# A change to a kernel

A Trainium2 kernel in raw Bass. Each change is traced through the code before it is run; then its result is given, and at the end why.

## The inputs

From the reference program:

~~~python
kernel_name = 'mk_adj_seq_d2_adj_r2_354db5'
~~~

The reference program's inputs, by name, type and shape:

~~~text
x: float32 [16, 512, 128]
adj: int32 [16, 512, 512]
L0_gnn_W1: float32 [128, 128]
L0_gnn_a1: float32 [256, 1]
L0_gnn_W2: float32 [128, 128]
L0_gnn_a2: float32 [256, 1]
L0_gnn_w_ff1: float32 [128, 512]
L0_gnn_b_ff1: float32 [512]
L0_gnn_w_ff2: float32 [512, 128]
L0_gnn_b_ff2: float32 [128]
L0_gnn_g_ln1: float32 [128]
L0_gnn_b_ln1: float32 [128]
L0_gnn_g_ln2: float32 [128]
L0_gnn_b_ln2: float32 [128]
L1_gnn_Wq: float32 [128, 128]
L1_gnn_bq: float32 [128]
L1_gnn_Wk: float32 [128, 128]
L1_gnn_bk: float32 [128]
L1_gnn_Wv: float32 [4, 128, 128]
L1_gnn_bv: float32 [4, 128]
L1_gnn_Wo: float32 [128, 128]
L1_gnn_bo: float32 [128]
L1_gnn_W1: float32 [128, 512]
L1_gnn_b1: float32 [512]
L1_gnn_W2: float32 [512, 128]
L1_gnn_b2: float32 [128]
L1_gnn_g1: float32 [128]
L1_gnn_beta1: float32 [128]
L1_gnn_g2: float32 [128]
L1_gnn_beta2: float32 [128]
~~~

## The kernel

This version passes the check below. Parts that the changes do not touch are left out, as marked.

~~~python
from contextlib import ExitStack
import concourse.bass as bass
from concourse import mybir
F32 = mybir.dt.float32
BF16 = mybir.dt.bfloat16
I32 = mybir.dt.int32
I8 = mybir.dt.int8
ALU = mybir.AluOpType
ACT = mybir.ActivationFunctionType
AX = mybir.AxisListType
P = 128
HEADS = 8
# ... lines 13 to 19 left out
        self.B, self.N, self.D = x.shape
        self.C = self.N // P
        self.F = ff
        self.FC = ff // P
        self.R = rel
        self.DH = self.D // HEADS
        assert self.D == P and self.N == 512 and self.F == 512 and self.DH == 16
def settle(eng, w):
    eng.sem_inc(w["settled"], 1)
class Preparation:
    def __init__(self, nc, z, w, io, keep, sb, banks, lent):
        def sem(name):
            return keep.enter_context(nc.semaphore("prep_" + name))
        D, R = z.D, z.R
# ... lines 34 to 43 left out
        self.turned, self.copied, self.mult, self.wcat_ready = sem("turned"), sem("copied"), sem("mult"), sem("wcat_ready")
# ... lines 45 to 81 left out
    def scalar(self, act):
        D, banks = self.z.D, self.banks
# ... lines 84 to 87 left out
        act.copy(self.raw1_t[:, :], banks[0][:, 0:D]).then_inc(self.copied, 1)
        act.copy(self.raw2_t[:, :], banks[1][:, 0:D]).then_inc(self.copied, 1)
        act.copy(self.right[:, 0:D], self.raw2[:, :]).then_inc(self.copied, 1)
        act.wait_ge(self.mult, 1)
        act.copy(self.right[:, D:D + 2], banks[2][:, 0:2]).then_inc(self.copied, 1)
        act.wait_ge(self.mult, 2)
        act.copy(self.w["wcat"][:, :], banks[3][:, 0:D + 4]).then_inc(self.wcat_ready, 1)
        act.wait_ge(self.consts_made, 2)
    def tensor(self, pe):
        D, banks, ident = self.z.D, self.banks, self.w["ident"]
# ... lines 98 to 102 left out
        pe.matmul(banks[2][:, 0:2], self.raw2_t[:, :], self.a2[:, :], start=True, stop=True).then_inc(self.mult, 1)
        pe.wait_ge(self.copied, 4)
        pe.matmul(banks[3][:, 0:D + 4], self.raw1_t[:, :], self.right[:, :], start=True, stop=True).then_inc(self.mult, 1)
# ... lines 106 to 109 left out
        D, R, w = self.z.D, self.z.R, self.w
# ... lines 111 to 133 left out
class FirstQueries:
    def __init__(self, z, w, xs, scratch, shared, sem):
        self.z, self.w, self.xs, self.scratch, self.sem = z, w, xs, scratch, sem
        H, N, C, D, R6 = HEADS, z.N, z.C, z.D, 6 * z.DH
# ... lines 138 to 145 left out
        self.parts = [take(3 * N // 2).bitcast(BF16).rearrange("p (t n) -> p t n", t=3) for _ in range(2)]
        self.rest = [take(N) for _ in range(2)]
        assert at[0] <= (z.B - 1) * C * (D + 4)
        self.o = take(C * D).rearrange("p (c d) -> p c d", c=C)
    def own_x(self, act, bank):
        act.copy(self.x_own[:, :, :], self.xs[:, 0, :, :]).then_inc(self.sem("x_own"), 1)
        act.wait_ge(self.sem("x_done"), 1)
        act.copy(self.x_t[:, :], bank).then_inc(self.sem("misc_read"), 1)
    def first_part(self, act, bank, n):
        act.wait_ge(self.sem("qk"[n] + "_done"), 1)
        act.activation(self.parts[n][:, 0, :], bank, ACT.Identity,
                       bias=self.w["b" + "qk"[n]][:, :]).then_inc(self.sem(f"part0_ready{n}"), 1)
    def second_part(self, act, n):
        act.wait_ge(self.sem("misc_read"), n + 2)
        act.copy(self.parts[n][:, 1, :], self.rest[n][:, :]).then_inc(self.sem(f"part1_ready{n}"), 1)
    def remainder(self, dve, bank, n):
        dve.wait_ge(self.sem("qk"[n] + "_done"), 1)
        dve.wait_ge(self.sem(f"part0_ready{n}"), 1)
        dve.scalar_tensor_tensor(out=self.rest[n][:, :], in0=bank, scalar=self.w["b" + "qk"[n]][:, :],
                                 in1=self.parts[n][:, 0, :], op0=ALU.add, op1=ALU.subtract).then_inc(self.sem("misc_read"), 1)
    def third_part(self, pool, n):
        pool.wait_ge(self.sem(f"part1_ready{n}"), 1)
        pool.tensor_tensor(self.parts[n][:, 2, :], self.rest[n][:, :], self.parts[n][:, 1, :],
                           ALU.subtract).then_inc(self.sem(f"part2_ready{n}"), 1)
# ... lines 170 to 177 left out
    def move(self, sp):
        for n in range(2):
            for t in range(3):
                sp.wait_ge(self.sem(f"part{t}_ready{n}"), 1)
                sp.dma_start(self.scratch[0, n, t].rearrange("d h i -> h d i"),
                             self.parts[n][:, t, :]).then_inc(self.sem(f"parts_out{n}"), 16)
        for n in range(2):
            sp.wait_ge(self.sem(f"parts_out{n}"), 48)
            for lo, hi, src in stack_moves(self.z, self.scratch[0, n], n):
                sp.dma_start((self.q_stack0, self.k_stack0)[n][lo:hi, :, :], src).then_inc(self.sem("stacked"), 16)
def stack_moves(z, src, n):
    T, DH, H, N = 3 * z.DH, z.DH, HEADS, z.N
# ... lines 190 to 193 left out
    return [(0, T, src[0:1].to_broadcast([3, DH, H, N])),
            (T, T + 2 * DH, src[1:2].to_broadcast([2, DH, H, N])),
            (T + 2 * DH, T + 3 * DH, src[2])]
def graph_layer(nc, z, w, io, xs, codes, spread, shared, first_qk, keep):
    with ExitStack() as ctx:
        def sb(name, shape, dt=F32):
            return ctx.enter_context(nc.sbuf_tensor("a_" + name, shape, dt))
        def ps(name, shape, dt=F32):
            return ctx.enter_context(nc.psum_tensor("a_" + name, shape, dt))
        def sem(name):
            return keep.enter_context(nc.semaphore("a_" + name))
        B, N, D, C, FC = z.B, z.N, z.D, z.C, z.FC
# ... lines 206 to 209 left out
        xw = shared[:, :].rearrange("p (b c d) -> p b c d", b=B, c=C)
        s1_own = sb("s1_own", [P, C, 1])
        s2_own = sb("s2_own", [P, C])
# ... lines 213 to 221 left out
        total = [sb(f"total{k}", [P, C]) for k in range(2)]
        inv = [sb(f"inv{k}", [P, C]) for k in range(2)]
        y = [sb(f"y{k}", [P, C, D]) for k in range(2)]
        stats = [sb(f"stats{k}", [P, C, 6]) for k in range(2)]
# ... lines 226 to 232 stand in the diff
        sq_dump = sb("sq_dump", [P, C, N], BF16)
        pair = ps("pair", [P, 2, 512])
        turn = ps("turn", [P, 512])
        row = [ps(f"row{k}", [P, 512]) for k in range(2)]
# ... lines 237 to 245 left out
        xw_done, xw_ready, s1_ready, s2_ready = sem("xw_done"), sem("xw_ready"), sem("s1_ready"), sem("s2_ready")
# ... lines 247 to 250 left out
        max_ready = [sem(f"max_ready{k}") for k in range(2)]
        leak_ready = [sem(f"leak_ready{k}") for k in range(2)]
        score_ready = [sem(f"score_ready{k}") for k in range(2)]
# ... lines 254 to 256 left out
        hw_done, hw_ready = sem("hw_done"), sem("hw_ready")
        round2_done = sem("round2_done")
        summed = [sem(f"summed{k}") for k in range(2)]
        stats_ready = [sem(f"stats_ready{k}") for k in range(2)]
# ... lines 261 to 269 stand in the diff
        ff_done = sem("ff_done")
        lent = [hid[:, 2 * k:2 * k + 2, :].rearrange("p f n -> p (f n)") for k in range(2)] + [
            y[k][:, :, :].rearrange("p c d -> p (c d)").bitcast(BF16) for k in range(2)]
        prep = Preparation(nc, z, w, io, keep, sb, mid + row, lent)
        ctx.enter_context(nc.allow_non_contiguous_dma(reason="a few hundred values, once"))
        block = ctx.enter_context(nc.Block())
        def steps(eng, step):
# ... lines 277 to 280 left out
            with eng.Fori(4, B - 1) as t:
                step(t, True, True, True, True, True)
            for t in range(B - 1, B + 3):
                step(t, t < B, t - 1 < B, t - 2 < B, True, False)
        def encode(eng, b, chunks):
            eng.wait_ge(adj_loaded, 16 * b + 16)
            eng.wait_ge(code_turned, b)
            settle(eng, w)
# ... lines 289 to 292 left out
        @block.sync
        def _(sp):
            def load(t):
                sp.wait_ge(x_turned, t)
                settle(sp, w)
                sp.dma_start(x_in[:, :, :], io["x"][t, :, :].rearrange("(p c) d -> p c d", c=C)).then_inc(x_loaded, 16)
                sp.wait_ge(code_ready, C * t)
                settle(sp, w)
                sp.dma_start(adj_in[:, :, :], io["adj"][t, :, :].rearrange("(p c) j -> p c j", c=C)).then_inc(adj_loaded, 16)
                sp.dma_start(xs[:, t, :, :], io["x"][t, :, :].rearrange("(p c) d -> p c d", c=C)).then_inc(xs_loaded, 16)
            load(0)
            load(1)
            prep.sync(sp)
            with sp.Fori(2, B) as t:
                load(t)
            first_qk.move(sp)
        @block.tensor
        def _(pe):
# ... lines 311 to 324 left out
            def turn_codes(b):
                pe.wait_ge(code_ready, C * b + C)
                if isinstance(b, int) and b < 2:
                    pe.wait_ge(xw_ready, b)
# ... lines 329 to 389 left out
            def step(t, begin, first, second, feed, more):
                last = isinstance(t, int) and t == B + 2
# ... lines 392 to 395 left out
                if last:
                    pe.wait_ge(hw_ready, B)
# ... lines 398 to 407 left out
                if begin:
# ... lines 409 to 412 left out
                if last:
# ... lines 414 to 416 left out
                if second:
                    if not begin:
                        pe.wait_ge(summed[0], t - 2)
                    round_two(t - 2)
                if begin:
                    spread_row(0, t)
                if first:
                    if begin:
                        pe.wait_ge(xw_ready, t + 1)
# ... lines 426 to 428 left out
        @block.scalar
        def _(act):
            def step(t, begin, first, second, feed, more):
                last = isinstance(t, int) and t == B + 2
                if last:
                    act.wait_ge(norm_ready[1], 1)
                    first_qk.own_x(act, bank0)
                if begin:
                    act.wait_ge(x_turned, t + 1)
                    act.wait_ge(xw_done, t)
                    act.copy(x_t[:, :], turn[:, :]).then_inc(x_t_ready, 1)
                if feed:
                    act.wait_ge(h_turned, t - 2)
                    act.wait_ge(mid_done, FC * (t - 3))
                    act.copy(h_t[:, :], out[:, :]).then_inc(h_t_ready, 1)
                if begin:
                    act.wait_ge(code_turned, t + 1)
                    act.copy(codes[:, t, :, :], code_ps[:, :, :]).then_inc(codes_kept, 1)
                if last:
# ... lines 448 to 451 left out
                if last:
                    first_qk.second_part(act, 0)
                if begin:
# ... lines 455 to 457 left out
                    act.copy(s1_own[:, :, :].rearrange("p (a c) o -> p a c o", a=2),
                             both.rearrange("p a (c d) -> p a c d", c=2)[:, :, :, D + 3:D + 4]).then_inc(s1_ready, 1)
                    act.copy(xw[:, t, :, :].rearrange("p (a c) d -> p a (c d)", a=2), both).then_inc(xw_ready, 1)
                if feed:
                    hidden(t - 3, 2)
                if second:
# ... lines 464 to 466 left out
                if second:
# ... lines 468 to 470 left out
                    for c in range(C):
                        mm = act.activation(hw_n[:, c, :], hw[:, c, 0:D], ACT.Copy, scale=inv[1][:, c:c + 1])
# ... lines 473 to 475 left out
                if begin:
                    act.wait_ge(codes_kept, t + 1)
                    act.wait_ge(flag_ready, t)
                    act.activation(sq_dump[:, :, :], codes[:, t, :, :], ACT.Square, bias=w["minus_half"][:, :],
                                   accum_out=spread[:, bass.ds(t, 1)]).then_inc(flag_ready, 1)
                if last:
                    first_qk.first_part(act, bank0, 1)
# ... lines 483 to 489 stand in the diff
                    act.wait_ge(hw_done, t)
                    if not (isinstance(t, int) and t == 1):
# ... lines 492 to 502 stand in the diff
                act.activation(hid[:, f, :], mid[f % 2][:, :], ACT.Relu, bias=w["bff1"][0][:, f:f + 1]).then_inc(hid_ready, 1)
            def exps(k, b, chunks):
                act.wait_ge(max_ready[k], b + 1)
                act.wait_ge(inv_ready[k], b)
                for c in chunks:
                    act.wait_ge(score_ready[k], C * b + c + 1)
                    act.activation(att[k][:, c, :], att[k][:, c, :], ACT.Exp, bias=neg_max[k][:, c:c + 1],
                                   accum_out=total[k][:, c:c + 1]).then_inc(exp_ready[k], 1)
            def rstds(k, b):
                act.wait_ge(mv_ready[k], C * b + C)
                act.activation(lnv[k][:, :], mv[k][:, :, 1], ACT.Ln, bias=w["eps"][:, :]).then_inc(ln_done[k], 1)
                act.wait_ge(ln_done[k], b + 1)
                if k == 0:
# ... lines 516 to 522 stand in the diff
        @block.vector
        def _(dve):
            def reach(k, b):
                dve.wait_ge(row_ready[k], b + 1)
                dve.wait_ge(edge_ready, b + 1)
                if k == 0:
                    dve.wait_ge(hw_done, b)
                    dve.wait_ge(s2_ready, b + 1)
# ... lines 531 to 533 left out
                settle(dve, w)
                for c in range(C):
                    dve.tensor_tensor_reduce(att[k][:, c, :], row[k][:, :], no_edge[:, c, :], 1.0, LOWEST,
                                             ALU.add, ALU.max, top[k][:, c:c + 1]).then_inc(masked[k], 1)
            def negate(k, b, s2):
                dve.wait_ge(masked[k], C * b + C)
                dve.scalar_tensor_tensor(out=neg_top[k][:, :], in0=top[k][:, :], scalar=-1.0, in1=s2,
                                         op0=ALU.mult, op1=ALU.subtract).then_inc(negated[k], 1)
                dve.wait_ge(negated[k], b + 1)
                dve.scalar_tensor_tensor(out=neg_max[k][:, :], in0=neg_top[k][:, :], scalar=LEAK, in1=neg_top[k][:, :],
                                         op0=ALU.mult, op1=ALU.min).then_inc(max_ready[k], 1)
            def combine(k, b, s2):
                for c in range(C):
                    dve.wait_ge(leak_ready[k], C * b + c + 1)
                    dve.scalar_tensor_tensor(out=att[k][:, c, :], in0=att[k][:, c, :], scalar=s2[:, c:c + 1],
                                             in1=leaked[k][:, c, :], op0=ALU.add, op1=ALU.max).then_inc(score_ready[k], 1)
# ... lines 550 to 553 left out
            def scale_rows(b):
                dve.wait_ge(inv_ready[0], b + 1)
                dve.wait_ge(hw_done, b)
                for c in range(C):
                    mm = dve.tensor_scalar(xw_n[:, c, :], xw[:, b, c, 0:D + 2], inv[0][:, c:c + 1], None, ALU.mult)
                mm.then_inc(scaled[0], 1)
            def norm_stats(k, b):
                dve.wait_ge(summed[k], b + 1)
# ... lines 562 to 568 stand in the diff
                for c in range(C):
                    dve.bn_aggr(mv[k][:, c, :], stats[k][:, c, :]).then_inc(mv_ready[k], 1)
            def norm_finish(b):
                dve.wait_ge(mv_ready[0], C * b + C)
                for c in range(C):
                    dve.scalar_tensor_tensor(out=y[0][:, c, :], in0=y[0][:, c, :], scalar=mv[0][:, c, 0:1],
                                             in1=w["ln"][:, 0, :], op0=ALU.subtract, op1=ALU.mult).then_inc(centred[0], 1)
                dve.wait_ge(rstd_ready[0], b + 1)
                dve.wait_ge(centred[0], C * b + C)
                dve.wait_ge(h_turned, b)
                dve.wait_ge(summed[1], b)
                for c in range(C):
# ... lines 581 to 591 stand in the diff
                if isinstance(t, int) and t == B + 2:
                    first_qk.remainder(dve, bank0, 0)
                    first_qk.remainder(dve, bank0, 1)
                if second:
# ... lines 596 to 607 stand in the diff
                    combine(1, t - 2, hw[:, :, D])
                if first:
                    reach(0, t - 1)
                    negate(0, t - 1, s2_own[:, :])
                if second:
                    invert(1, t - 2)
                if first:
# ... lines 615 to 621 stand in the diff
                if first:
                    invert(0, t - 1)
                    scale_rows(t - 1)
# ... lines 625 to 631 stand in the diff
                    dve.wait_ge(norm_ready[0], t - 2)
                    dve.tensor_tensor(y[0][:, :, :], turn[:, :].rearrange("p (c d) -> p c d", c=C), xs[:, t - 2, :, :],
                                      ALU.add).then_inc(summed[0], 1)
                    norm_stats(0, t - 2)
# ... lines 636 to 640 left out
        @block.gpsimd
        def _(pool):
            def leak(k, b, s2):
                for c in range(C):
                    pool.wait_ge(masked[k], C * b + c + 1)
                    if not (isinstance(b, int) and b == 0):
                        pool.wait_ge(score_ready[k], C * (b - 1) + c + 1)
                    settle(pool, w)
                    pool.tensor_scalar(leaked[k][:, c, :], att[k][:, c, :], s2[:, c:c + 1], LEAK,
                                       ALU.add, ALU.mult).then_inc(leak_ready[k], 1)
            def norm_apply(b):
                gain = w["ln"][:, 2, :].unsqueeze(1).to_broadcast([P, C, D])
# ... lines 653 to 660 stand in the diff
                if begin and isinstance(t, int) and t == 0:
                    encode(pool, 0, range(C // 2, C))
                if second:
                    leak(1, t - 2, hw[:, :, D])
                if first:
                    leak(0, t - 1, s2_own)
                if more:
                    encode(pool, t + 1, range(C // 2, C))
                if isinstance(t, int) and t == B + 2:
                    first_qk.third_part(pool, 0)
                    first_qk.third_part(pool, 1)
                if feed:
                    norm_apply(t - 3)
            prep.gpsimd(pool)
            steps(pool, step)
def attention(nc, block, z, w, xs, codes, spread, scratch, first_qk, sem, keep):
    with ExitStack() as ctx:
        def sb(name, shape, dt=F32):
            return ctx.enter_context(nc.sbuf_tensor("b_" + name, shape, dt))
        def ps(name, shape, dt=F32):
            return ctx.enter_context(nc.psum_tensor("b_" + name, shape, dt))
        B, N, D, C, H, DH, R = z.B, z.N, z.D, z.C, HEADS, z.DH, z.R
        G, GH = 2, HEADS // 2
        S = G * C
# ... lines 685 to 706 left out
        mv = sb("mv", [P, C, 2])
        lnv = sb("lnv", [P, C])
        rstd = sb("rstd", [P, C])
        shift = sb("shift", [P, C])
# ... lines 711 to 718 left out
        consts = keep.enter_context(nc.semaphore("b_consts"))
        flag_step = keep.enter_context(nc.semaphore("b_flag_step"))
        flag_turned = keep.enter_context(nc.semaphore("b_flag_turned"))
        flagged = keep.enter_context(nc.semaphore("b_flagged"))
# ... lines 723 to 731 left out
        def live(b):
            return not isinstance(b, int) or 0 <= b < B
# ... lines 734 to 767 left out
        def _(sp):
            def run(path, rels):
                def load_stacks(b, par):
                    past(sp, sem("score_ready1"), S * (b - 1))
                    settle(sp, w)
                    for n in range(2):
                        sp.wait_ge(sem(f"parts_out{n}"), 48 * (b + 1))
                        for lo, hi, src in stack_moves(z, scratch[par, n], n):
                            sp.dma_start((q_stack, k_stack)[n][par][lo:hi, :, :], src).then_inc(sem("stacked"), 16)
                def load_tops(t, b, par, g):
                    sp.wait_ge(sem("misc_read"), reads_before(path, t, f"top{g}") + 1)
                    for n in range(2):
                        dst = q_stack[par][K + n:K + n + 1, GH * g:GH * (g + 1), :].rearrange("o h i -> o (h i)")
                        sp.dma_start(dst, top_t[g][n * GH * C:(n + 1) * GH * C, :]).then_inc(sem(f"tops_in{g}"), 16)
                def store_parts(b, par, n):
                    past(sp, sem("stacked"), 96 * (b - 1))
                    settle(sp, w)
                    for t in range(3):
                        sp.wait_ge(sem(f"part{t}_ready{n}"), b + 1)
                        sp.dma_start(scratch[par, n, t].rearrange("d h i -> h d i"),
                                     parts[n][:, t, :]).then_inc(sem(f"parts_out{n}"), 16)
                def turn(b, par):
                    if live(b + 1) and not (isinstance(b, int) and b == -1):
                        load_stacks(b + 1, (par + 1) % 2)
                    if live(b):
                        load_tops(b, b, par, 1)
                    if live(b + 1):
                        load_tops(b, b + 1, (par + 1) % 2, 0)
                    if live(b + 2):
                        store_parts(b + 2, par, 0)
                        store_parts(b + 2, par, 1)
                turns(sp, turn)
                for n in range(2):
                    sp.wait_ge(sem(f"parts_out{n}"), 48 * B)
            both_paths(sp, run)
        @block.tensor
        def _(pe):
# ... lines 805 to 914 left out
        def _(act):
            def run(path, rels):
                NR = len(rels)
                def exps(b, s, u):
# ... lines 919 to 923 left out
                    act.activation(prob[s % 2][:, 2 * u:2 * u + 2, :], score[u][:, :, :], ACT.Exp,
                                   scale=float(DH) ** -0.5).then_inc(sem("exp_ready"), 1)
# ... lines 926 to 940 left out
                def item(t, par, name, by):
# ... lines 942 to 952 left out
                    elif name in ("q", "k"):
                        n = "qk".index(name)
                        act.wait_ge(sem(f"parts_out{n}"), 48 * b)
                        act.activation(parts[n][:, 0, :], misc[:, :], ACT.Identity,
                                       bias=w["b" + name][:, :]).then_inc(sem(f"part0_ready{n}"), 1)
                    elif name[0] == "v" and path == 0:
                        past(act, sem("picked_used"), NR * S * (b - 1))
                        vpar, half = (par + by) % 2, int(name[1])
                        for k in range(2):
# ... lines 962 to 964 left out
                            last = act.copy(dval[vpar][:, c, :, 0:DH], src[:, 1, :, :])
# ... lines 966 to 979 left out
                        act.wait_ge(sem("gained"), b)
# ... lines 981 to 991 left out
                        act.wait_ge(sem("centred"), C * b)
                        act.activation(rstd[:, :], lnv[:, :], ACT.Exp, scale=-0.5).then_inc(sem("rstd_ready"), 1)
                def centre(b, chunks):
                    if live(b):
                        act.wait_ge(sem("shift_ready"), b + 1)
                        for c in chunks:
                            act.activation(y[:, c, :], y[:, c, :], ACT.Identity, bias=shift[:, c:c + 1],
                                           scale=rstd[:, c:c + 1]).then_inc(sem("centred"), 1)
# ... lines 1000 to 1029 left out
        def _(dve):
# ... lines 1031 to 1035 left out
            def run(path, rels):
# ... lines 1037 to 1066 left out
                def masks(b, par):
# ... lines 1068 to 1076 left out
                    for rel, code in enumerate(rels):
                        if code is not None:
                            dve.tensor_scalar(mask[rel][:, :, :], codes[:, b, :, :], code, None, ALU.is_equal)
                        else:
# ... lines 1081 to 1083 left out
                            dve.scalar_tensor_tensor(out=mask[rel][:, :, :].rearrange("p c n -> p (c n)"),
                                                     in0=codes[:, b, :, :].rearrange("p c n -> p (c n)"), scalar=float(R - 1),
                                                     in1=mask[rel][:, :, :].rearrange("p c n -> p (c n)"),
                                                     op0=ALU.is_gt, op1=ALU.add).then_inc(sem("mask_ready"), 1)
                    dve.wait_ge(sem("mask_ready"), b + 1)
                def item(t, name, by):
# ... lines 1090 to 1100 left out
                    elif name in ("o0", "o1"):
# ... lines 1102 to 1107 left out
                        dve.tensor_tensor(dst, src[:, :, :, 0:DH], inv[g][:, :, :].unsqueeze(3).to_broadcast([P, C, GH, DH]),
                                          ALU.mult).then_inc(sem("misc_read"), 1)
                    else:
                        dve.wait_ge(sem("gained"), b)
                        dve.tensor_tensor(y[:, :, :], misc[:, :].rearrange("p (c d) -> p c d", c=C), xs[:, b, :, :],
                                          ALU.add).then_inc(sem("misc_read"), 1)
                def norm_stats(t):
                    b = t - 1
                    if live(b):
# ... lines 1117 to 1119 left out
                        dve.wait_ge(sem("shift_ready"), b)
                        dve.wait_ge(sem("stats_ready"), C * b + C)
                        settle(dve, w)
                        for c in range(C):
                            dve.bn_aggr(mv[:, c, :], stats[:, c, :]).then_inc(sem("mv_ready"), 1)
                def shifts(b):
                    if live(b):
                        dve.wait_ge(sem("rstd_ready"), b + 1)
                        dve.wait_ge(sem("centred"), C * b)
                        dve.scalar_tensor_tensor(out=shift[:, :], in0=mv[:, :, 0], scalar=-1.0, in1=rstd[:, :],
                                                 op0=ALU.mult, op1=ALU.mult).then_inc(sem("shift_ready"), 1)
# ... lines 1131 to 1160 left out
        @block.gpsimd
        def _(pool):
# ... lines 1163 to 1170 left out
            def run(path, rels):
                NR = len(rels)
                def pick(b, par, s):
# ... lines 1174 to 1176 left out
                    for rel in range(NR):
# ... lines 1178 to 1180 left out
                        for hh in range(POOL_HEADS):
                            pool.wait_ge(sem("exp_ready"), 2 * (S * b + s) + hh // 2 + 1)
                            pool.tensor_tensor(picked[(NR * s + rel) % 2][:, hh, :], prob[s % 2][:, hh, :], m[:, s % C, :],
                                               ALU.mult).then_inc(sem("picked_pool"), 1)
                def third_part(b, n):
                    if live(b):
                        pool.wait_ge(sem(f"part1_ready{n}"), b + 1)
                        pool.tensor_tensor(parts[n][:, 2, :], rest[n][:, :], parts[n][:, 1, :],
                                           ALU.subtract).then_inc(sem(f"part2_ready{n}"), 1)
                def norm_gain(b):
                    if live(b):
                        pool.wait_ge(sem("centred"), C * b + C)
                        settle(pool, w)
                        gain = w["ln"][:, 4, :].unsqueeze(1).to_broadcast([P, C, D])
                        pool.tensor_tensor(xs[:, b, :, :], y[:, :, :], gain, ALU.mult).then_inc(sem("gained"), 1)
                def norm_bias(b):
                    if live(b):
                        pool.wait_ge(sem("gained"), b + 1)
                        settle(pool, w)
                        bias = w["ln"][:, 5, :].unsqueeze(1).to_broadcast([P, C, D])
                        pool.tensor_tensor(xs[:, b, :, :], xs[:, b, :, :], bias, ALU.add).then_inc(sem("normed"), 1)
                def turn(b, par):
                    for s in range(S):
# ... lines 1204 to 1208 left out
                        if s == 1 or isinstance(b, int) and b == B and s == 7:
# ... lines 1210 to 1212 left out
        return sem("normed")
def feed_forward(nc, block, z, w, xs, attended, out, keep):
    with ExitStack() as ctx:
        def sb(name, shape, dt=F32):
            return ctx.enter_context(nc.sbuf_tensor("c_" + name, shape, dt))
        def ps(name, shape, dt=F32):
            return ctx.enter_context(nc.psum_tensor("c_" + name, shape, dt))
        def sem(name):
            return keep.enter_context(nc.semaphore("c_" + name))
        ROUNDS = 3
        ROOT_GUESS = float(0x5F3759DF)
        B, N, D, C, FC = z.B, z.N, z.D, z.C, z.FC
# ... lines 1225 to 1227 left out
        y = sb("y", [P, C, D])
        res = sb("res", [P, C, D])
        stats = sb("stats", [P, C, 6])
        mv = sb("mv", [P, C, 2])
# ... lines 1232 to 1238 stand in the diff
        own, turned, x_t_ready = sem("own"), sem("turned"), sem("x_t_ready")
# ... lines 1240 to 1247 stand in the diff
            with eng.Fori(2, B) as t:
                step(t, True, True)
            step(B, False, True)
        @block.sync
        def _(sp):
            def store(b):
                sp.wait_ge(normed, b + 1)
                settle(sp, w)
                sp.dma_start(out[b, :, :].rearrange("(p c) d -> p c d", c=C), res[:, :, :]).then_inc(stored, 16)
            store(0)
            with sp.Fori(1, B) as b:
                store(b)
            sp.wait_ge(stored, 16 * B)
        @block.tensor
        def _(pe):
            def step(t, first, second):
                if first:
                    pe.wait_ge(own, t + 1)
                    pe.wait_ge(x_t_ready, t)
                    for c in range(C):
                        mm = pe.transpose(turn[:, c * P:(c + 1) * P], x_own[:, c, :], w["ident"][:, :])
                    mm.then_inc(turned, 1)
                if second:
                    pe.wait_ge(summed, t - 1)
                    for c in range(C):
                        at = down[:, c * D:(c + 1) * D]
                        pe.matmul(at, w["ones3"][:, :], w["bias3"][:, 2 * D:3 * D], start=True, stop=False)
                        for f in range(FC):
                            if c == 0:
                                pe.wait_ge(hid_ready[f], t)
                            mm = pe.matmul(at, hid[:, f, c * P:(c + 1) * P], w["wff2"][1][:, f, :],
                                           start=False, stop=(f == FC - 1))
                    mm.then_inc(down_done, 1)
                if first:
                    pe.wait_ge(x_t_ready, t + 1)
                    for f in range(FC):
                        pe.wait_ge(hid_ready[f], t)
                        pe.matmul(mid[f][:, :], w["wff1"][1][:, f * P:(f + 1) * P], x_t[:, :],
                                  start=True, stop=True).then_inc(mid_done[f], 1)
            steps(pe, step)
        @block.scalar
        def _(act):
            def step(t, first, second):
                if first:
                    act.wait_ge(turned, t + 1)
                    act.wait_ge(mid_done[FC - 1], t)
                    act.copy(x_t[:, :], turn[:, :]).then_inc(x_t_ready, 1)
                    act.wait_ge(down_done, t)
# ... lines 1296 to 1306 stand in the diff
            def inverse_root(b):
                each = 2 + 3 * ROUNDS
                n = [0]
                def then(ins):
                    n[0] += 1
                    ins.then_inc(root_step, 1)
                    dve.wait_ge(root_step, each * b + n[0])
                then(dve.tensor_scalar(var[:, :], mv[:, :, 1], LN_EPS, None, ALU.add))
                then(dve.tensor_scalar(rstd[:, :].bitcast(I32), var[:, :].bitcast(I32), -0.5, ROOT_GUESS, ALU.mult, ALU.add))
                for _ in range(ROUNDS):
                    then(dve.tensor_tensor(square[:, :], rstd[:, :], rstd[:, :], ALU.mult))
                    then(dve.scalar_tensor_tensor(out=square[:, :], in0=square[:, :], scalar=-0.5, in1=var[:, :],
                                                  op0=ALU.mult, op1=ALU.mult))
                    then(dve.scalar_tensor_tensor(out=rstd[:, :], in0=square[:, :], scalar=1.5, in1=rstd[:, :],
                                                  op0=ALU.add, op1=ALU.mult))
            def take(t):
                dve.wait_ge(attended, t + 1)
                dve.wait_ge(turned, t)
                dve.tensor_copy(x_own[:, :, :], xs[:, t, :, :]).then_inc(own, 1)
            def step(t, first, second):
# ... lines 1327 to 1348 stand in the diff
            step(1, True, True)
            with dve.Fori(2, B - 1) as t:
                take(t + 1)
# ... lines 1352 to 1375 stand in the diff
            return till.enter_context(nc.sbuf_tensor(name, shape, dt))
        xs = sb("xs", [P, z.B, z.C, z.D])
        codes = sb("codes", [P, z.B, z.C, z.N], I8)
        spread = sb("spread", [P, z.B])
        w = {
            "settled": keep.enter_context(nc.semaphore("settled")),
            "ident": sb("ident", [P, P]), "ident_b": sb("ident_b", [P, P], BF16),
            "bff1": [sb(f"bff1_{k}", [P, z.FC]) for k in range(2)],
            "wq": sb("wq", [P, z.D]), "wk": sb("wk", [P, z.D]), "wo": sb("wo", [P, z.D]),
            "bq": sb("bq", [P, 1]), "bk": sb("bk", [P, 1]),
            "wv": sb("wv", [P, z.R, z.D]),
            "bias3": sb("bias3", [3, 3 * z.D + z.R * z.D], BF16), "ones3": sb("ones3", [3, P], BF16),
            "ln": sb("ln", [P, 8, z.D]),
            "eps": sb("eps", [P, 1]), "minus_half": sb("minus_half", [P, 1]),
        }
        shared = sb("shared", [P, z.B * z.C * (z.D + 4)])
        scratch = nc.dram_tensor("scratch", [2, 2, 3, z.DH, HEADS, z.N], BF16, kind="Internal").ap()
        made = {}
        def sem(name):
            if name not in made:
                made[name] = keep.enter_context(nc.semaphore("b_" + name))
            return made[name]
        first_qk = FirstQueries(z, w, xs, scratch, shared, sem)
        w["wff1"], w["wff2"] = [None, sb("wff1_1", [P, z.F])], [None, sb("wff2_1", [P, z.FC, z.D])]
        with ExitStack() as first:
# ... lines 1401 to 1409 stand in the diff
    from concourse.bass_utils import run_bass_kernel_spmd
    nc = bacc.Bacc("TRN2", target_bir_lowering=False, num_devices=1)
    arrays, io = {}, {}
    for name in INPUTS:
        a = np.ascontiguousarray(inputs[name])
        arrays["in_" + name] = a
        io[name] = nc.dram_tensor("in_" + name, a.shape, mybir.dt.from_np(a.dtype), kind="ExternalInput").ap()
    out = nc.dram_tensor("out", inputs["x"].shape, F32, kind="ExternalOutput").ap()
    build(nc, io, out)
    r = run_bass_kernel_spmd(nc, [arrays], core_ids=[0])
    return r.results[0]["out"]
~~~

## The check

Each version is built for the chip and then run in the instruction-level simulator with its race detector on. The run must end, and the outputs must be finite and agree with the reference within bounds. A version can fail by a data race, a semaphore race, a deadlock, NaN or inf, wrong values, a read of memory that it has not written, or a refusal by the build. The simulator fills memory that was never written with NaN and refuses most reads of bytes that still belong to an earlier tile.

## Change 1, to the kernel above

~~~diff
--- before.py
+++ after.py
@@ -226,7 +226,7 @@
         mv = [sb(f"mv{k}", [P, C, 2]) for k in range(2)]
         lnv = [sb(f"lnv{k}", [P, C]) for k in range(2)]
         rstd = [sb(f"rstd{k}", [P, C]) for k in range(2)]
-        shift = [sb(f"shift{k}", [P, C]) for k in range(2)]
+        shift = sb("shift", [P, C])
         h = sb("h", [P, C, D])
         h_t = sb("h_t", [P, N])
         hid = sb("hid", [P, FC, N])
@@ -261,9 +261,9 @@
         mv_ready = [sem(f"mv_ready{k}") for k in range(2)]
         ln_done = [sem(f"ln_done{k}") for k in range(2)]
         rstd_ready = [sem(f"rstd_ready{k}") for k in range(2)]
-        shift_ready = [sem(f"shift_ready{k}") for k in range(2)]
+        shift_ready = sem("shift_ready")
         centred = [sem(f"centred{k}") for k in range(2)]
-        gained = [sem(f"gained{k}") for k in range(2)]
+        gained = sem("gained")
         norm_ready = [sem(f"norm_ready{k}") for k in range(2)]
         h_turned, h_t_ready = sem("h_turned"), sem("h_t_ready")
         mid_done, hid_ready = sem("mid_done"), sem("hid_ready")
@@ -483,7 +483,7 @@
                     first_qk.second_part(act, 1)
                 if feed:
                     rstds(1, t - 3)
-                    centre(1, t - 3)
+                    centre(t - 3)
                 if second:
                     rstds(0, t - 2)
                 if first:
@@ -492,11 +492,17 @@
                         act.wait_ge(scaled[1], t - 1)
                     act.copy(hw[:, :, :].rearrange("p (a c) d -> p a (c d)", a=2),
                              pair[:, :, 0:2 * (D + 2)]).then_inc(hw_ready, 1)
-            def centre(k, b):
-                act.wait_ge(shift_ready[k], b + 1)
+                if begin:
+                    act.wait_ge(xw_ready, t + 1)
+                    act.wait_ge(max_ready[0], t)
+                    act.wait_ge(score_ready[0], C * t)
+                    act.wait_ge(leak_ready[0], C * t)
+                    act.copy(s2_own[:, :], xw[:, t, :, D + 2]).then_inc(s2_ready, 1)
+            def centre(b):
+                act.wait_ge(shift_ready, b + 1)
                 for c in range(C):
-                    act.activation(y[k][:, c, :], y[k][:, c, :], ACT.Identity, bias=shift[k][:, c:c + 1],
-                                   scale=rstd[k][:, c:c + 1]).then_inc(centred[k], 1)
+                    act.activation(y[1][:, c, :], y[1][:, c, :], ACT.Identity, bias=shift[:, c:c + 1],
+                                   scale=rstd[1][:, c:c + 1]).then_inc(centred[1], 1)
             def hidden(b, f):
                 act.wait_ge(mid_done, FC * b + f + 1)
                 act.wait_ge(ff_done, b)
@@ -516,7 +522,7 @@
                     act.wait_ge(norm_ready[0], b)
                 else:
                     act.wait_ge(centred[1], C * b)
-                    act.wait_ge(shift_ready[1], b)
+                    act.wait_ge(shift_ready, b)
                 act.activation(rstd[k][:, :], lnv[k][:, :], ACT.Exp, scale=-0.5).then_inc(rstd_ready[k], 1)
             prep.scalar(act)
             steps(act, step)
@@ -562,7 +568,7 @@
                 for c in range(C):
                     dve.bn_stats(stats[k][:, c, :], y[k][:, c, :]).then_inc(stats_ready[k], 1)
                 if k == 1:
-                    dve.wait_ge(shift_ready[1], b)
+                    dve.wait_ge(shift_ready, b)
                 dve.wait_ge(ln_done[k], b)
                 dve.wait_ge(stats_ready[k], C * b + C)
                 settle(dve, w)
@@ -581,11 +587,11 @@
                     last = dve.scalar_tensor_tensor(out=h[:, c, :], in0=y[0][:, c, :], scalar=rstd[0][:, c:c + 1],
                                                     in1=w["ln"][:, 1, :], op0=ALU.mult, op1=ALU.add)
                 last.then_inc(norm_ready[0], 1)
-            def norm_shift(k, b):
-                dve.wait_ge(rstd_ready[k], b + 1)
-                dve.wait_ge(centred[k], C * b)
-                dve.scalar_tensor_tensor(out=shift[k][:, :], in0=mv[k][:, :, 0], scalar=-1.0, in1=rstd[k][:, :],
-                                         op0=ALU.mult, op1=ALU.mult).then_inc(shift_ready[k], 1)
+            def norm_shift(b):
+                dve.wait_ge(rstd_ready[1], b + 1)
+                dve.wait_ge(centred[1], C * b)
+                dve.scalar_tensor_tensor(out=shift[:, :], in0=mv[1][:, :, 0], scalar=-1.0, in1=rstd[1][:, :],
+                                         op0=ALU.mult, op1=ALU.mult).then_inc(shift_ready, 1)
             def step(t, begin, first, second, feed, more):
                 if begin and isinstance(t, int) and t == 0:
                     encode(dve, 0, range(C // 2))
@@ -596,12 +602,6 @@
                     reach(1, t - 2)
                     negate(1, t - 2, hw[:, :, D])
                 if first:
-                    dve.wait_ge(xw_ready, t)
-                    dve.wait_ge(max_ready[0], t - 1)
-                    dve.wait_ge(score_ready[0], C * (t - 1))
-                    dve.wait_ge(leak_ready[0], C * (t - 1))
-                    settle(dve, w)
-                    dve.tensor_copy(s2_own[:, :], xw[:, t - 1, :, D + 2]).then_inc(s2_ready, 1)
                     dve.wait_ge(codes_kept, t)
                     dve.tensor_scalar(no_edge[:, :, :], codes[:, t - 1, :, :], 0.0, MASKED, ALU.is_le, ALU.mult).then_inc(edge_ready, 1)
                 if second:
@@ -615,7 +615,7 @@
                     combine(0, t - 1, s2_own)
                 if feed:
                     dve.wait_ge(ff_done, t - 2)
-                    dve.wait_ge(gained[1], t - 3)
+                    dve.wait_ge(gained, t - 3)
                     dve.tensor_tensor(y[1][:, :, :], out[:, :].rearrange("p (c d) -> p c d", c=C), h[:, :, :],
                                       ALU.add).then_inc(summed[1], 1)
                     norm_stats(1, t - 3)
@@ -625,7 +625,7 @@
                 if more:
                     encode(dve, t + 1, range(C // 2))
                 if feed:
-                    norm_shift(1, t - 3)
+                    norm_shift(t - 3)
                 if second:
                     dve.wait_ge(round2_done, t - 1)
                     dve.wait_ge(xs_loaded, 16 * (t - 1))
@@ -653,8 +653,8 @@
                 bias = w["ln"][:, 3, :].unsqueeze(1).to_broadcast([P, C, D])
                 pool.wait_ge(centred[1], C * b + C)
                 settle(pool, w)
-                pool.tensor_tensor(xs[:, b, :, :], y[1][:, :, :], gain, ALU.mult).then_inc(gained[1], 1)
-                pool.wait_ge(gained[1], b + 1)
+                pool.tensor_tensor(xs[:, b, :, :], y[1][:, :, :], gain, ALU.mult).then_inc(gained, 1)
+                pool.wait_ge(gained, b + 1)
                 settle(pool, w)
                 pool.tensor_tensor(xs[:, b, :, :], xs[:, b, :, :], bias, ALU.add).then_inc(norm_ready[1], 1)
             def step(t, begin, first, second, feed, more):
@@ -1232,7 +1232,6 @@
         var = sb("var", [P, C])
         square = sb("square", [P, C])
         rstd = sb("rstd", [P, C])
-        shift = sb("shift", [P, C])
         turn = ps("turn", [P, 512])
         mid = [ps(f"mid{k}", [P, 512]) for k in range(FC)]
         down = ps("down", [P, 512])
@@ -1240,8 +1239,7 @@
         mid_done = [sem(f"mid_done{f}") for f in range(FC)]
         hid_ready = [sem(f"hid_ready{f}") for f in range(FC)]
         down_done, summed, stats_ready, mv_ready = sem("down_done"), sem("summed"), sem("stats_ready"), sem("mv_ready")
-        root_step, shift_ready = sem("root_step"), sem("shift_ready")
-        centred, gained, normed, stored = sem("centred"), sem("gained"), sem("normed"), sem("stored")
+        root_step, centred, normed, stored = sem("root_step"), sem("centred"), sem("normed"), sem("stored")
         def steps(eng, step):
             step(0, True, False)
             step(1, True, True)
@@ -1296,11 +1294,6 @@
                     for f in range(FC):
                         act.wait_ge(mid_done[f], t + 1)
                         act.activation(hid[:, f, :], mid[f][:, :], ACT.Gelu, bias=w["bff1"][1][:, f:f + 1]).then_inc(hid_ready[f], 1)
-                if second:
-                    act.wait_ge(shift_ready, t)
-                    for c in range(C):
-                        act.activation(y[:, c, :], y[:, c, :], ACT.Identity, bias=shift[:, c:c + 1],
-                                       scale=rstd[:, c:c + 1]).then_inc(centred, 1)
             steps(act, step)
         @block.vector
         def _(dve):
@@ -1327,22 +1320,27 @@
                 if second:
                     b = t - 1
                     dve.wait_ge(down_done, t)
-                    dve.wait_ge(gained, b)
+                    dve.wait_ge(normed, b)
                     dve.tensor_tensor(y[:, :, :], down[:, :].rearrange("p (c d) -> p c d", c=C), xs[:, b, :, :],
                                       ALU.add).then_inc(summed, 1)
                     dve.wait_ge(summed, t)
                     for c in range(C):
                         dve.bn_stats(stats[:, c, :], y[:, c, :]).then_inc(stats_ready, 1)
-                    dve.wait_ge(shift_ready, b)
                     dve.wait_ge(stats_ready, C * t)
                     settle(dve, w)
                     for c in range(C):
                         dve.bn_aggr(mv[:, c, :], stats[:, c, :]).then_inc(mv_ready, 1)
                     dve.wait_ge(mv_ready, C * t)
-                    dve.wait_ge(centred, C * b)
+                    for c in range(C):
+                        dve.scalar_tensor_tensor(out=y[:, c, :], in0=y[:, c, :], scalar=mv[:, c, 0:1], in1=w["ln"][:, 6, :],
+                                                 op0=ALU.subtract, op1=ALU.mult).then_inc(centred, 1)
                     inverse_root(b)
-                    dve.scalar_tensor_tensor(out=shift[:, :], in0=mv[:, :, 0], scalar=-1.0, in1=rstd[:, :],
-                                             op0=ALU.mult, op1=ALU.mult).then_inc(shift_ready, 1)
+                    dve.wait_ge(centred, C * t)
+                    dve.wait_ge(stored, 16 * b)
+                    for c in range(C):
+                        last = dve.scalar_tensor_tensor(out=res[:, c, :], in0=y[:, c, :], scalar=rstd[:, c:c + 1],
+                                                        in1=w["ln"][:, 7, :], op0=ALU.mult, op1=ALU.add)
+                    last.then_inc(normed, 1)
             take(0)
             take(1)
             take(2)
@@ -1352,24 +1350,11 @@
                 step(t, True, True)
             step(B - 1, True, True)
             step(B, False, True)
-        @block.gpsimd
-        def _(pool):
-            def norm_apply(b):
-                gain = w["ln"][:, 6, :].unsqueeze(1).to_broadcast([P, C, D])
-                bias = w["ln"][:, 7, :].unsqueeze(1).to_broadcast([P, C, D])
-                pool.wait_ge(centred, C * b + C)
-                pool.wait_ge(stored, 16 * b)
-                pool.tensor_tensor(res[:, :, :], y[:, :, :], gain, ALU.mult).then_inc(gained, 1)
-                pool.wait_ge(gained, b + 1)
-                pool.tensor_tensor(res[:, :, :], res[:, :, :], bias, ALU.add).then_inc(normed, 1)
-            norm_apply(0)
-            with pool.Fori(1, B) as b:
-                norm_apply(b)
 INPUTS = ["x", "adj"] + ["L0_gnn_" + n for n in (
     "W1", "a1", "W2", "a2", "w_ff1", "b_ff1", "w_ff2", "b_ff2", "g_ln1", "b_ln1", "g_ln2", "b_ln2")] + [
     "L1_gnn_" + n for n in ("Wq", "bq", "Wk", "bk", "Wv", "bv", "Wo", "bo", "W1", "b1", "W2", "b2",
                             "g1", "beta1", "g2", "beta2")]
-def build(nc, io, out):
+def build(nc, io, out, upto=9):
     z = Sizes(io["x"], io["L0_gnn_w_ff1"].shape[1], io["L1_gnn_Wv"].shape[0])
     with ExitStack() as keep:
         def sb(name, shape, dt=F32, till=keep):
@@ -1401,9 +1386,24 @@
             w["wcat"] = sb("wcat", [P, z.D + 4], till=first)
             w["wff1"][0], w["wff2"][0] = sb("wff1_0", [P, z.F], till=first), sb("wff2_0", [P, z.FC, z.D], till=first)
             graph_layer(nc, z, w, io, xs, codes, spread, shared, first_qk, keep)
+        if upto == 1:
+            dump(nc, z, xs, out, keep)
+            return
         with nc.Block() as block:
             normed = attention(nc, block, z, w, xs, codes, spread, scratch, first_qk, sem, keep)
-            feed_forward(nc, block, z, w, xs, normed, out, keep)
+            if upto != 2:
+                feed_forward(nc, block, z, w, xs, normed, out, keep)
+        if upto == 2:
+            dump(nc, z, xs, out, keep)
+            return
+def dump(nc, z, xs, out, keep):
+    s = keep.enter_context(nc.semaphore("dump"))
+    with nc.Block() as block:
+        @block.sync
+        def _(sp):
+            for b in range(z.B):
+                sp.dma_start(out[b, :, :].rearrange("(p c) d -> p c d", c=z.C), xs[:, b, :, :]).then_inc(s, 16)
+            sp.wait_ge(s, 16 * z.B)
 def kernel(**inputs):
     import numpy as np
     from concourse import bacc
~~~

### Trace

1. Hunks in order.
- Graph layer: `shift` becomes one [128, C] buffer instead of two; `shift_ready` and `gained` become single semaphores.
- Scalar `step`: call `centre(t - 3)`. A new `if begin:` block copies `xw[:, t, :, D + 2]` to `s2_own` and increments `s2_ready`. `centre` is fixed to index 1.
- `rstds`, `norm_stats`, `norm_shift` and `norm_apply` use the new names.
- Vector `step`: the `s2_own` copy leaves, with its waits on `xw_ready`, `max_ready[0]`, `score_ready[0]`, `leak_ready[0]` and its `settle`.
- Feed-forward: `shift`, `shift_ready`, `gained` go. The scalar centring and the whole gpsimd block go. Vector now centres with gain, then writes `res` with rstd and bias.
- `build` gains `upto=9`; `dump` is added.

2. Renaming. The old calls were `centre(1, t - 3)` and `norm_shift(1, t - 3)`, so index 0 of `shift` was not used by the printed lines. The uses `shift_ready` in `rstds`, `norm_stats`, `centre`, `norm_shift` and `gained` in `norm_apply` and the sum are all unindexed now. Lines left out could hold another indexed use; none is printed. The single `shift` is read by `centre` under `shift_ready >= b + 1` and rewritten after `dve.wait_ge(centred[1], C * b)`, so all C earlier readers are finished.

3. New scalar copy, ordering of its source. C is 4. At t=0 it waits `xw_ready >= 1`, and the only printed increment is the scalar copy of `both` into `xw[:, t]`, earlier in the same step. At a middle t=5 it waits 6, which needs the copy of t=5 to be complete. Program order alone is thus not relied on. At t=B-1 the wait is B; steps from B on have `begin` false.

4. New scalar copy, overwriting `s2_own`. Can a reader of batch t-1 still be at work? Readers are `negate(0, ...)`, `combine(0, ...)` on vector and `leak(0, ...)` on gpsimd. At t=5, `max_ready[0] >= 5` means batches 0..4 finished `negate`: its second instruction increments after `negated` was waited for. `score_ready[0] >= 20` covers five batches of four combines, and `leak_ready[0] >= 20` the leaks. Every reader of batch 4 has completed. At t=0 the three values are 0.

5. Do the readers of the new value wait for scalar? `reach(0, b)` has `dve.wait_ge(s2_ready, b + 1)`. For b=5 the sixth increment is from scalar step 5. `negate` and `combine` follow on vector. Gpsimd waits `masked[0]`, incremented by the reductions behind that wait. The chain scalar, `s2_ready`, vector, `masked`, gpsimd is whole. `s2_ready` now has scalar as sole printed incrementer, so no two engines can meet one wait.

6. The removed vector waits guarded other things perhaps.
- `scale_rows(b)` reads `xw[:, b, c, 0:D + 2]`, written by scalar. Vector no longer waits `xw_ready`, but it has seen `s2_ready >= b + 1`, and the scalar copy issued that only after `xw_ready >= b + 1`. Covered.
- `neg_top[0]` rewritten by `negate(0, b)`: the previous reader is ordered by scalar's `max_ready[0] >= b` before `s2_ready`. Covered.
- `att[0]` rewritten by `reach`: gpsimd's leak reads and the combines of b-1 are inside the same scalar waits; the exps side rests on lines 531-533, left out but not altered.
- `no_edge` rewritten in step t: its readers of step t-1 and `reach(1, t - 2)` are confirmed by `dve.wait_ge(masked[k], C * b + C)` in both `negate` calls. At t=1 there is no earlier reader.

7. Could the moved copy make a cycle? Scalar's end of step t waits on combine(0, t-1), which vector issues in step t. That combine needs `s2_ready >= t`, from the end of scalar step t-1, and `leak_ready[0]` from gpsimd step t. Nothing in it needs scalar's end of step t. `exps(0, t-1)` already waits for the same `score_ready`; its call is left out, but `hw_done >= t` comes after `scale_rows(t - 1)`, itself after the exponentials. At t=1: vector `reach(0, 0)` needs `s2_ready >= 1`; scalar step 0 gives it with waits 1, 0, 0, 0. In step t+1, `negate(1, t - 1, hw[:, :, D])` needs the `hw` copy standing just before the new block, so vector waits for that place already. No cycle.

8. Operands: `xw[:, t, :, D + 2]` is [128, 4] fp32 strided SBUF, output [128, 4]. A plain copy by the scalar engine is legal, and `act.copy(codes[:, t, :, :], ...)` shows a register index in its operand. The missing `settle` only removes an increment of `settled`; each of the four conditions is still waited for on scalar's stream.

9. Later reuse of `shared`: `own_x` writes into it at t = B+2 on scalar. The `s2_own` reads of batches 0..B-1 were followed by `s2_ready`, vector's scores and scalar's waits on them in steps up to B, so they are complete.

10. Feed-forward, buffer by buffer, b = t-1.
- `y`: the sum waits `normed >= b`. At t=1 that is 0; at t=5, 4, so batches 0..3 are written out and their `y` reads done. Only the last of four writes increments; per the PSUM page of the Trainium skill the VectorE queue is strict FIFO, and the vector page has the next instruction held by the drain, so the last completion closes the earlier ones.
- `stats`: next `bn_stats` comes after `mv_ready >= C * t` of the previous step.
- `mv`: readers are the centring instructions, waited by `dve.wait_ge(centred, C * t)`, and the first step of `inverse_root`, waited through `root_step`. The dropped `shift_ready` guarded a reader that is gone.
- `y` in place: `mv_ready >= C * t` sits in front, and `bn_stats` reads finished at `stats_ready >= C * t`.
- `rstd`: its last write is waited in `then`; its new readers end before `normed`, waited at the next sum.

The vector page warns that the drain does not make a read after write safe; each such pair here (`mv`, `y`, `rstd`) has a semaphore wait.

11. `res`: vector waits `stored >= 16 * b` before writing. At t=1: 0. At t=2: 16, store 0, which needs `normed >= 1` from t=1. At t=B: 16(B-1). The store waits `normed >= b + 1`. No loop between sync and vector, and each value is one full DMA count.

12. Arithmetic: ((y - mean) * ln6) * rstd + ln7, equal to the former ((y - mean) * rstd) * ln6 + ln7. Gain and bias rows 6 and 7 match the removed gpsimd code. Who loads `ln` is left out, but `attended` reaches vector from gpsimd after gpsimd itself used `ln`, and the graph layer's vector already reads rows 0 and 1. Shapes are [128, 128] with [128, 1] fp32 scalars; all operands lie in SBUF from partition 0.

13. Removed waits of scalar and gpsimd: `hid` rewriting still has `down_done >= t`; `x_t` still `mid_done`. PE still waits `summed >= t - 1` before `down`. No printed line waits on `gained` or `shift_ready` there. `root_step` counts 11 per batch, unchanged.

14. `upto` defaults to 9 and `build(nc, io, out)` passes none, so neither `dump` path runs and `feed_forward` is built.

15. Weighing: no unordered access, cycle or wrong count was found. The riskiest access is the scalar write of `s2_own` against vector and gpsimd readers of the previous batch, closed by `act.wait_ge(leak_ready[0], C * t)` with its two companions, and for the new readers by `dve.wait_ge(s2_ready, b + 1)`. The forecast is a pass.

Verdict before the run: it passes the check (chance of passing: 88 in 100).

### Result

The version passed the check.

## Why change 1 passed

A near version failed with a data race:

~~~text
RaceCondition: Single-core race (core 0)
WRITE(c_y) without proper synchronization with prior op READ(c_y) which is DVE instruction #2047, but this WRITE is only synchronized with DVE instructions through #2046.
Prior Instruction I-14857 : DVE TensorScalarPtr wait:S[c_stored]>=0 out=[dt.float32@c_res_set:[[512, 128], [1, 128]]] in=[dt.float32@c_y_set:[[512, 128], [1, 128]], dt.float32@c_rstd_set:[[4, 128], [1, 1]], dt.float32@ln_set+896:[[1024, 128], [1, 128]]] op0=AluOpType.mult reverse0=False op1=AluOpType.add reverse1=False apply_transpose=False is_tensor_scalar_addr=False is_scalar_tensor_tensor=True is_tensor_tensor_scan=False negate_second_output=False 
[cut]
~~~

From that version to this one:

~~~diff
--- before.py
+++ after.py
@@ -1321,4 +1321,5 @@
                     b = t - 1
                     dve.wait_ge(down_done, t)
+                    dve.wait_ge(normed, b)
                     dve.tensor_tensor(y[:, :, :], down[:, :].rearrange("p (c d) -> p c d", c=C), xs[:, b, :, :],
                                       ALU.add).then_inc(summed, 1)
~~~

The place that the near version broke is `y` in the feed-forward. Vector now reads `y` as `in0` when it writes `res`, and one step later the residual sum overwrites all of `y`. Only the last of the four `res` instructions increments `normed`, and `dve.wait_ge(normed, b)` in front of the sum is what orders those reads before the write.

The near version lacks just that line. Its message names WRITE(c_y) against a prior READ(c_y): the prior instruction has `out` in `c_res_set`, `in` from `c_y_set` and `c_rstd_set`, and waits `c_stored>=0`, so it is a `res` write of batch 0. The instruction that writes is cut from the message, but the first write to `y` after the `res` writes is the next sum, and later writes of `y` stand behind waits on newer DVE instructions; the message says the write is synchronized with DVE only through #2046, while the reader is #2047. With the wait, the sum of batch b starts after b completed increments of `normed`.

The deciding rule comes from the message: a DVE write to bytes that an earlier DVE instruction reads needs a wait or an explicit drain, and queue order alone does not count. Before the change, `dve.wait_ge(gained, b)` held this place for the gpsimd reader of `y`.

The vector page measures stale read-after-write on one engine; it does not measure this write-after-read, so harm on a chip is not run and unclear.

The trace in hindsight. The forecast was right. Step 10 decided it: it names `normed >= b` as the guard of `y`. Step 15 ranks `s2_own` as the riskiest access instead; the near version's race lay in `c_y`. Step 10's claim that the last of four completions closes the earlier ones rests on queue order and on the drain, and it leaves out the vector page's line that a next op that is not held starts earlier; the pass agrees with the claim in the checker only. Steps 2, 6, 7 and 12 rest partly on left-out lines: other indexed uses, the `att[0]` guards, the `exps` call and the load of `ln`. The result settles these for the simulator.

To carry over. When work on a buffer moves from one engine onto the engine that also rewrites it, check that the rewrite still comes behind a wait or an explicit drain that covers the last new reader, since the checker did not accept DVE queue order here.
